# A change to a kernel

A Trainium2 kernel in Tile. Each change is traced through the code before it is run; then its result is given, and at the end why.

## The kernel

This version passes the check below. Parts that the changes do not touch are left out, as marked.

~~~python
import math
from contextlib import ExitStack
import concourse.bass as bass
import concourse.tile as tile
from concourse import bass_utils, mybir
from concourse._compat import with_exitstack
from concourse.masks import make_identity
F32 = mybir.dt.float32
F32R = mybir.dt.float32r
BF16 = mybir.dt.bfloat16
I32 = mybir.dt.int32
AF = mybir.ActivationFunctionType
ALU = mybir.AluOpType
AX = mybir.AxisListType
P = 128
T = 512
NT = T // P
DM = 256
NH0, HD0, CH = 16, 16, 64
NE, HF, TOPK = 8, 128, 2
DI, NS = 512, 16
NDI = DI // P
NHL, DH = 8, 64
HID = NHL * DH
# ... lines 25 to 34 stand in the diff
    B = a["x"].shape[0]
    N = B * NT
    MT = -(-(N * TOPK + NE - 1) // MG) * MG
    nc.scalar.preload_act_table_set("natural_log_exp_and_others")
    const = ctx.enter_context(tc.tile_pool(name="const", bufs=1))
    psum = {}
    dram = ctx.enter_context(tc.tile_pool(name="dram", bufs=1, space=bass.MemoryType.DRAM))
    def one(name, pool="one"):
        return psum[pool].tile([P, 512], F32, tag=pool, name=name)
    def two(name):
        return psum["two"].tile([P, 1024], F32, tag="two", name=name)
    def psum_pools(scope, layer, **banks):
        for k, n in banks.items():
            psum[k] = scope.enter_context(
                tc.tile_pool(name=f"ps_{k}{layer}", bufs=n, space=bass.MemoryType.PSUM)
            )
    def per_seq(tag, shape):
# ... lines 52 to 58 stand in the diff
    xr_d = per_seq("xr_d", [P, NT, DM])
# ... lines 60 to 67 stand in the diff
    sc_d = dram.tile([2 * B, T], F32, tag="sc_d", name="sc_d")
    s16 = const.tile([2 * B, T], F32, tag="s16", name="s16")
    cc = const.tile([P, B, NT, 1 + 2 * NS], F32, tag="cc", name="cc")
    cvals = (1e-6, 1e-5, math.log(HD0 ** -0.5), math.log(1.0 / (HD0 * HD0)))
    cst4 = const.tile([P, len(cvals)], F32, tag="cst4", name="cst4")
    for i, v in enumerate(cvals):
        nc.gpsimd.memset(cst4[:, i : i + 1], v)
    eps6, eps5, lnq, lnq2 = (cst4[:, i : i + 1] for i in range(len(cvals)))
    def split(hi, lo, src):
        nc.scalar.copy(hi, src)
        nc.vector.tensor_tensor(lo, src, hi, ALU.subtract)
    def mm3(ps, lhs, rhs, n=2):
        terms = [(h, l, k) for k in range(n) for h, l in ((0, 0), (0, 1), (1, 0))]
        for i, (h, l, k) in enumerate(terms):
            nc.tensor.matmul(ps, lhsT=lhs(h, k), rhs=rhs(l, k), start=(i == 0), stop=(i == len(terms) - 1))
# ... lines 83 to 96 left out
    def norm_stats(pool, src, tag):
# ... lines 98 to 102 left out
        rs = pool.tile([P, NT], F32, tag=f"{tag}_rs", name=f"{tag}_rs")
        nc.scalar.activation(rs, mv[:, :, 1], AF.Ln, bias=eps5)
        nc.scalar.activation(rs, rs, AF.Exp, scale=-0.5)
        return mv, rs
    def sigmoid(dst, src):
        nc.scalar.activation(dst, src, AF.Exp, scale=-1.0)
        nc.vector.tensor_scalar(dst, dst, SAT, None, ALU.min)
        nc.scalar.activation(dst, dst, AF.Ln, bias=1.0)
        nc.scalar.activation(dst, dst, AF.Exp, scale=-1.0)
    def transposed(name, src):
        for k in range(2):
            pt = one(f"{name}_{k}")
            for j in range(NT):
                nc.tensor.transpose(pt[:, j * P : (j + 1) * P], src[:, j, k * P : (k + 1) * P], ident)
            yield k, pt
    def run(streams):
        streams = [[0.0, s] for s in streams]
        while streams:
            s = min(streams, key=lambda s: s[0])
            f = next(s[1], None)
            if f is None:
# ... lines 124 to 129 stand in the diff
        wk = l0.enter_context(tc.tile_pool(name="l0w", bufs=2))
        big = l0.enter_context(tc.tile_pool(name="l0b", bufs=1))
        gates_scope = ExitStack()
        gp = gates_scope.enter_context(tc.tile_pool(name="l0g", bufs=2))
        stage = lambda n, name: gp.tile([P, n], F32, tag="stage", name=name)
        wgate = load_split("wgate", cst, stage)
        wqk = load_split("wqk", cst, stage)
        wvg = load_split("wvg", cst, stage)
        wo = load("wo", cst)
# ... lines 139 to 147 stand in the diff
            out=lblk, in_=lblk, pattern=[[-1, P]], compare_op=ALU.is_gt, fill=0.0, base=0, channel_multiplier=1
        )
        nc.gpsimd.memset(lblk[CH:P, 0:CH], 0.0)
        upper = cst.tile([P, P], F32, tag="upper", name="upper")
        nc.gpsimd.memset(upper, 1.0)
        nc.gpsimd.affine_select(
            out=upper, in_=upper, pattern=[[1, P]], compare_op=ALU.is_ge, fill=0.0, base=0, channel_multiplier=-1
        )
# ... lines 156 to 168 stand in the diff
        nc.vector.memset(onesb, 1.0)
        cones = cst.tile([P, 2], F32, tag="cones", name="cones")
        nc.gpsimd.memset(cones, 0.0)
        nc.gpsimd.memset(cones[0:CH, 0:1], 1.0)
        nc.gpsimd.memset(cones[CH:P, 1:2], 1.0)
        hmask = cst.tile([P, 8], F32, tag="hmask", name="hmask")
        nc.gpsimd.memset(hmask, 1.0)
        nc.gpsimd.affine_select(
            out=hmask, in_=hmask, pattern=[[-HD0, 8]], compare_op=ALU.is_ge, fill=0.0, base=0, channel_multiplier=1
        )
        nc.gpsimd.affine_select(
            out=hmask, in_=hmask, pattern=[[HD0, 8]], compare_op=ALU.is_ge, fill=0.0, base=HD0 - 1,
            channel_multiplier=-1,
        )
# ... lines 183 to 188 stand in the diff
        rows = cst.tile([P, TOPK, N], I32, tag="rows", name="rows")
# ... lines 190 to 207 stand in the diff
            nc.sync.dma_start(out=xnT_d[b], in_=xT.bitcast(F32))
            pg = one(f"pg{b}")
            mm3(pg[0 : NH0 + NE, :], lambda h, k: wgate[:, h, k, :], lambda h, k: xT[:, h, k, :])
            gT = gp.tile([NH0 + NE, T], F32, tag="gT", name=f"gT{b}")
            nc.scalar.copy(gT, pg[0 : NH0 + NE, :])
            pgt = one(f"pgt{b}")
            for j in range(NT):
                nc.tensor.transpose(
                    pgt[:, j * 24 : (j + 1) * 24], gT[:, j * P : (j + 1) * P], ident[0 : NH0 + NE, 0 : NH0 + NE]
# ... lines 217 to 227 left out
        def dispatch():
            with tc.tile_pool(name="disp", bufs=1) as dp:
                def small(shape, name, dt=F32):
                    return dp.tile(shape, dt, tag=name, name=name)
# ... lines 232 to 264 left out
                inc = small([P, NE, N], "inc")
# ... lines 266 to 269 left out
                i128 = small([P, N], "i128")
                nc.gpsimd.iota(i128, [[P, N]], base=0, channel_multiplier=0, allow_small_or_imprecise_dtypes=True)
                cmp = small([P, NE, N], "cmp")
                nc.vector.tensor_tensor(
                    cmp, inc[:, :, N - 1 : N].to_broadcast([P, NE, N]), i128[:, None, :].to_broadcast([P, NE, N]),
                    ALU.is_gt,
                )
                nt = small([P, NE], "nt")
                nc.vector.tensor_reduce(nt, cmp, AX.X, ALU.add)
                ends = small([P, NE], "ends")
                nc.vector.tensor_tensor_scan(ends, cont[:, 0, 1 : 1 + NE], nt, 0.0, ALU.mult, ALU.add)
# ... lines 281 to 291 stand in the diff
                nc.vector.tensor_scalar(sel, sel, -far, far, ALU.mult, ALU.add)
                nc.vector.tensor_tensor(pos, pos, sel, ALU.add)
                nc.vector.tensor_reduce(rowf[:, 0, :], pos, AX.X, ALU.min)
                nc.vector.tensor_copy(rows, rowf)
                for i in range(TOPK):
                    nc.vector.tensor_tensor(
                        ex, pos, rowf[:, i, :, None].to_broadcast([P, N, NE]), ALU.is_equal
                    )
                    nc.vector.tensor_tensor(ex, ex, sp[:, :, 0:NE], ALU.mult)
                    nc.vector.tensor_reduce(gates[:, i, :], ex, AX.X, ALU.add)
                it = small([P, MT], "it")
                nc.gpsimd.iota(it, [[1, MT]], base=0, channel_multiplier=0, allow_small_or_imprecise_dtypes=True)
                big_ = small([P, MT, NE], "big_")
                nc.vector.tensor_tensor(
                    big_, it[:, :, None].to_broadcast([P, MT, NE]), ends[:, None, :].to_broadcast([P, MT, NE]),
                    ALU.is_ge,
# ... lines 308 to 325 stand in the diff
                    )
                    apart(ins, "scatter")
        def apart(ins, key):
            tc.declare_no_dep(ins.ins, group=key, reason="rows of their own")
            tc.add_to_no_dep_group(key, ins.ins)
        def experts(g, mp):
            xs = mp.tile([P, MG, DM], F32, tag="xsr", name=f"xsr{g}")
            r0 = g * MG * P
            nc.sync.dma_start(out=xs, in_=xs_d[r0 : r0 + MG * P, :].rearrange("(q p) d -> p q d", p=P))
            ws = []
            for q in range(MG):
                i = g * MG + q
                w = mp.tile([P, 6 * HF], F32, tag="we", name=f"we{i}", bufs=2 * MG)
                nc.gpsimd.indirect_dma_start(
                    out=w, out_offset=None, in_=a["we"],
                    in_offset=bass.IndirectOffsetOnAxis(ap=wrow[:, i : i + 1], axis=0),
                )
                ws.append(w)
            xT = mp.tile([P, 2, T], F32, tag="xsT", name=f"xsT{g}")
# ... lines 345 to 368 left out
            ins = nc.sync.dma_start(out=ys_d[r0 : r0 + MG * P, :].rearrange("(q p) d -> p q d", p=P), in_=ys)
            apart(ins, "experts")
        def retention(b):
            xT = wk.tile([P, 2, 2, T], F32R, tag="xT", name=f"rxT{b}")
# ... lines 373 to 375 left out
            gtb = gt[:, b * NT : (b + 1) * NT, :]
# ... lines 377 to 381 left out
            nc.tensor.matmul(pd[:, 64:128], lhsT=ublk, rhs=gtf, start=True, stop=True)
            for j in range(NT):
                for hf in range(2):
                    o = 128 + (j * 2 + hf) * 2
                    nc.tensor.matmul(
                        pd[:, o : o + 2],
                        lhsT=gtrep[:, j, hf * 8 : (hf + 1) * 8, :].rearrange("p h d -> p (h d)"),
                        rhs=cones, start=True, stop=True,
                    )
            ed = wk.tile([P, 144], F32, tag="ed", name=f"ed{b}")
# ... lines 392 to 397 stand in the diff
                pp = one(f"pqk{b}_{i}", "proj")
                mm3(pp, lambda h, k: wqk[:, h, k, i * P : (i + 1) * P], lambda h, k: xT[:, h, k, :])
                nc.scalar.copy(dst[:, hf, :], pp)
            yield
            state = None
            for j in range(NT):
                n = f"{b}_{j}"
                j0 = j * P
                pvg, ptk = one(f"pvg{n}", "proj"), one(f"ptk{n}", "proj")
                mm3(pvg, lambda h, k: xT[:, h, k, j0 : j0 + P], lambda h, k: wvg[:, h, k, :])
                for i, src in enumerate((qT, kT)):
                    for hf in range(2):
                        o = (2 * i + hf) * P
                        nc.tensor.transpose(ptk[:, o : o + P], src[:, hf, j0 : j0 + P], ident)
                ssq = wk.tile([P, 3], F32, tag="ssq", name=f"ssq{n}")
                for i, src in enumerate((ptk[:, 0:DM], ptk[:, DM:512], pvg[:, 0:DM])):
# ... lines 414 to 429 stand in the diff
                kd = wk.tile([P, NH0, HD0], F32, tag="kd", name=f"kd{n}")
                nc.vector.tensor_tensor(
                    kd, ptk[:, DM:512].rearrange("p (h d) -> p h d", h=NH0),
# ... lines 433 to 477 stand in the diff
                    first = j == 0 and c == 0
                    if not first:
                        for hf in range(2):
                            nc.tensor.matmul(
                                po[cs, DM + hf * P : DM + (hf + 1) * P],
                                lhsT=qT[:, hf, j0 + c * CH : j0 + (c + 1) * CH],
                                rhs=state[:, hf, :], start=True, stop=True,
                            )
                    if not (j == NT - 1 and c == 1):
# ... lines 487 to 494 stand in the diff
                            new, pkv[:, 0:256].rearrange("p (f e) -> p f e", f=2),
                            bdm[:, None, :].to_broadcast([P, 2, P]), ALU.mult,
                        )
                        if not first:
                            for hf in range(2):
                                e = 128 + (j * 2 + hf) * 2 + c
                                nc.vector.scalar_tensor_tensor(
                                    new[:, hf, :], state[:, hf, :], ed[:, e : e + 1], new[:, hf, :],
                                    ALU.mult, ALU.add,
# ... lines 504 to 534 left out
        def finish(b, fp):
            x1 = fp.tile([P, NT, DM], F32, tag="x1", name=f"x1{b}", bufs=1)
            nc.sync.dma_start(out=x1, in_=xa_d[b])
            for j in range(NT):
                n = b * NT + j
                for i in range(TOPK):
                    ye = fp.tile([P, DM], F32, tag="ye", name=f"ye{n}_{i}", bufs=4)
                    nc.gpsimd.indirect_dma_start(
                        out=ye, out_offset=None, in_=ys_d,
                        in_offset=bass.IndirectOffsetOnAxis(ap=rows[:, i, n : n + 1], axis=0),
# ... lines 545 to 547 left out
            mv, rs = norm_stats(fp, x1, "ln1")
# ... lines 549 to 567 left out
            xT = fp.tile([P, 2, 2, T], F32R, tag="xn1T", name=f"xn1T{b}", bufs=1)
# ... lines 569 to 577 left out
            xd = fp.tile([P, NDI, T], F32, tag="xd", name=f"xd{b}", bufs=1)
# ... lines 579 to 600 left out
            ssm = fp.tile([1 + 2 * NS, T], F32, tag="ssm", name=f"ssm{b}", bufs=1)
            nc.scalar.copy(ssm, pss[0 : 1 + 2 * NS, :])
            nc.sync.dma_start(out=ssm_d[b], in_=ssm)
            dtb = fp.tile([P, T], F32, tag="dtb", name=f"dtb{b}", bufs=1)
            nc.sync.dma_start(out=dtb, in_=ssm_d[b][0:1, :].to_broadcast([P, T]))
            pc = one(f"pc{b}")
            for j in range(NT):
                nc.tensor.transpose(
                    pc[:, j * 33 : (j + 1) * 33], ssm[:, j * P : (j + 1) * P],
                    ident[0 : 1 + 2 * NS, 0 : 1 + 2 * NS],
# ... lines 611 to 633 stand in the diff
                e = fp.tile([P, T], F32, tag="e", name=f"e{b}_{i}")
                dl = fp.tile([P, T], F32, tag="dl", name=f"dl{b}_{i}")
                nc.scalar.activation(e, dtb, AF.Abs, **aff)
                nc.scalar.activation(e, e, AF.Exp, scale=-1.0)
                nc.scalar.activation(e, e, AF.Ln, bias=1.0)
                nc.scalar.activation(dl, dtb, AF.Relu, **aff)
                nc.vector.tensor_tensor(dl, dl, e, ALU.add)
                nc.sync.dma_start(out=delta_d[b][:, i, :], in_=dl)
                nc.vector.tensor_tensor(xd[:, i, :], xd[:, i, :], dl, ALU.mult)
            nc.sync.dma_start(out=u_d[b], in_=xd)
            yield
        lbias = cst.tile([P, 1], F32, tag="lbias", name="lbias")
        nc.vector.memset(lbias, 20.0 * math.log(2.0))
        for b in range(B):
            gate(b)
# ... lines 649 to 654 stand in the diff
              for g in range(MT // MG):
                experts(g, mp)
                yield 0.35 * (g + 1) / (MT // MG)
        def retention_stream():
            for b in range(B):
                for i, _ in enumerate(retention(b)):
                    yield (b + (i + 1) / 9) / B
        def finish_stream():
            yield 0.355
            fp = l0.enter_context(tc.tile_pool(name="l0f", bufs=2))
            for b in range(B):
                at = max(0.36 + 0.64 * b / B, (b + 1) / B + 1e-3)
# ... lines 667 to 670 left out
    R = 2 * B
    psum_pools(ctx, 1, one=2, score=2, flip=2, turn=2)
    cst = ctx.enter_context(tc.tile_pool(name="l1c", bufs=1))
    sp = ctx.enter_context(tc.tile_pool(name="l1s", bufs=1))
    up = ctx.enter_context(tc.tile_pool(name="l1u", bufs=2))
    aneg, wout, gl, gh = (load(k, cst) for k in ("alog", "wout", "gl", "gh"))
    nc.scalar.activation(aneg, aneg, AF.Exp)
    nc.vector.tensor_scalar(aneg, aneg, -1.0, None, ALU.mult)
    before = cst.tile([P, P], F32, tag="before", name="before")
    nc.gpsimd.memset(before, 1.0)
    nc.gpsimd.affine_select(
        out=before, in_=before, pattern=[[-1, P]], compare_op=ALU.is_gt, fill=0.0, base=0, channel_multiplier=1
    )
    das = []
    for i in range(2):
# ... lines 686 to 706 stand in the diff
        nc.gpsimd.affine_select(
            out=logk, in_=logk, pattern=[[0, 1]], compare_op=ALU.is_ge, fill=math.log(KQ), base=-B,
            channel_multiplier=1,
        )
        ca = cst.tile([R, 4], F32, tag="ca", name="ca")
        nsmax, ap, an, nmax = (ca[:, i : i + 1] for i in range(4))
        nc.vector.tensor_reduce(nsmax, s16, AX.X, ALU.max, negate=True)
        nc.vector.tensor_scalar(ap, logk, math.log(T), None, ALU.subtract)
        nc.vector.tensor_scalar(an, ap, -1.0, None, ALU.mult)
        for it in range(ITERS - 1):
            cx = cst.tile([R, T], F32, tag="cx", name=f"cx{it}", bufs=1)
            cs = up.tile([R, 1], F32, tag="cs", name=f"cs{it}")
# ... lines 719 to 722 left out
            nc.vector.tensor_scalar(ap, nmax, cs, logk, ALU.subtract, ALU.add)
            nc.vector.tensor_scalar(an, ap, -1.0, None, ALU.mult)
            yield (it + 1) / ITERS
        nc.vector.tensor_scalar(s16, s16, ap, 0.0, ALU.add, ALU.min)
        nc.scalar.activation(s16, s16, AF.Exp)
        nc.sync.dma_start(out=sc_d, in_=s16)
        psc = one("pscol")
        for j in range(NT):
            nc.tensor.transpose(psc[:, j * R : (j + 1) * R], s16[:, j * P : (j + 1) * P], ident[0:R, 0:R])
        nc.vector.tensor_copy(scol.rearrange("p j r -> p (j r)"), psc[:, 0 : NT * R])
# ... lines 733 to 786 stand in the diff
        nc.sync.dma_start(out=xT.bitcast(F32), in_=xrT_d[b])
        qT = ap.tile([P, NHL // 2, T], F32, tag="qT", name=f"lqT{b}")
        kT = ap.tile([P, NHL // 2, T], F32, tag="kT", name=f"lkT{b}")
        v = ap.tile([P, NT, HID], F32, tag="v", name=f"lv{b}")
        for i in range(NHL // 2):
            for dst, w, sc in ((qT, wql, DH ** -0.5), (kT, wkvl, 1.0)):
                pp = one(f"lpp{b}_{i}")
                mm3(pp, lambda h, k: w[:, h, k, i * P : (i + 1) * P], lambda h, k: xT[:, h, k, :])
                nc.scalar.activation(dst[:, i, :], pp, AF.Copy, scale=sc)
            yield at(0.05 * (i + 1))
        for j in range(NT):
            pv = one(f"lpv{b}_{j}")
# ... lines 799 to 805 stand in the diff
            pSs = [one(f"lps{n}_{r}", "score") for r in range(2)]
            for i in range(NHL // 2):
                for r in range(2):
                    rs = slice(r * DH, (r + 1) * DH)
                    nc.tensor.matmul(
                        pSs[r][:, i * P : (i + 1) * P], lhsT=qT[rs, i, js], rhs=kT[rs, i, js],
# ... lines 812 to 831 left out
            po = one(f"lpav{n}")
            for i in range(NHL // 2):
                for r in range(2):
                    c = (2 * i + r) * DH
                    nc.tensor.matmul(
                        po[r * DH : (r + 1) * DH, i * P : (i + 1) * P], lhsT=v[:, j, c : c + DH],
                        rhs=pnT[:, r, i, :], start=True, stop=True,
                    )
            oT = ap.tile([P, NHL // 2, P], F32, tag="oT", name=f"loT{n}", bufs=2)
            nc.scalar.copy(oT.rearrange("p i t -> p (i t)"), po)
            pl = one(f"lpl{b}_{j}")
            for i in range(NHL // 2):
# ... lines 844 to 852 stand in the diff
        row = ap.tile([P, T], F32, tag="row", name=f"row{b}")
        nc.sync.dma_start(out=row, in_=sc_d[b : b + 1, :].to_broadcast([P, T]))
        xr = ap.tile([P, NT, DM], F32, tag="res", name=f"hxr{b}")
        nc.sync.dma_start(out=xr, in_=xr_d[b])
        xT = ap.tile([P, 2, 2, T], F32R, tag="xrT", name=f"hxT{b}")
        nc.sync.dma_start(out=xT.bitcast(F32), in_=xrT_d[b])
# ... lines 859 to 879 left out
        for j in range(NT):
            ins = nc.gpsimd.indirect_dma_start(
                out=xq_d, out_offset=bass.IndirectOffsetOnAxis(ap=idx[:, j : j + 1], axis=0), in_=xr[:, j, :],
                in_offset=None, bounds_check=NQ - 1, oob_is_err=False,
# ... lines 884 to 895 left out
        qT = ap.tile([P, NHL // 2, T], F32, tag="qT", name=f"hqT{b}")
        kT = ap.tile([P, NHL // 2, T], F32, tag="kT", name=f"hkT{b}")
# ... lines 898 to 912 left out
        for i in range(NHL // 2):
            pTs = []
            for r in range(2):
                n = f"{b}_{i}_{r}"
                rs = slice(r * DH, (r + 1) * DH)
# ... lines 918 to 937 left out
            po = one(f"hpav{b}_{i}")
# ... lines 939 to 947 left out
        for s in range(2):
# ... lines 949 to 954 left out
            nc.scalar.copy(rout[:, s, :], pr[:, 0:DM])
        rout_d = dram.tile([NQ, DM], F32, tag=f"rout{b}", name=f"rout_d{b}")
        nc.sync.dma_start(out=rout_d.rearrange("(s p) d -> p s d", p=P), in_=rout)
        g = ap.tile([P, NT, DM], F32, tag="res", name=f"g{b}")
        nc.gpsimd.memset(g, 0.0)
        for j in range(NT):
            nc.gpsimd.indirect_dma_start(
                out=g[:, j, :], out_offset=None, in_=rout_d,
# ... lines 963 to 975 stand in the diff
            stage = lambda n, name: ap.tile([P, n], F32, tag="pnTh", name=name, bufs=2)
# ... lines 977 to 988 stand in the diff
    run([descent_stream(), ssm_stream(), attention_stream()])
def _layout(i):
    import numpy as np
    def rows(w):
        w = np.asarray(w)
# ... lines 994 to 996 left out
    up = [np.asarray(i[f"L0_ffn_{n}"]).reshape(NE, 2, P, HF).transpose(0, 2, 1, 3).reshape(NE * P, 2 * HF)
# ... lines 998 to 1040 left out
~~~

## The check

Each version is built for the chip and then run in the instruction-level simulator with its race detector on. The run must end, and the outputs must be finite and agree with the reference within bounds. A version can fail by a data race, a semaphore race, a deadlock, NaN or inf, wrong values, a read of memory that it has not written, or a refusal by the build. The simulator fills memory that was never written with NaN and refuses most reads of bytes that still belong to an earlier tile. Tile gives a tile its slot at its first write; tiles of one tag take their slots in the order in which the code first writes them, while other ready work may be reordered; a deadlock over slots is found when the kernel is built. The race detector takes semaphore waits and drains, with what follows from them, as order. Queue order serves between TensorE's matmuls and transposes, except in the row-tile case below; on another engine it does not order a compute instruction's write after an earlier compute instruction's read, whatever the distance. It also counts as data races, when nothing orders them, two engines on one PSUM bank and 32-partition quadrant, reads included; two matmuls from different row tiles of one tiling mode into one bank and quadrant; and two Pool instructions in which different Q7 cores both read or both write the same 16 partitions, the cores being counted from each operand's start partition. A wait on an engine's compute instruction covers its earlier compute instructions. Most reads of SBUF or PSUM bytes last written under another tensor's name are refused, padding included.

## Change 1, to the kernel above

~~~diff
--- before.py
+++ after.py
@@ -25,10 +25,10 @@
 NQ = 256
 KQ, KKV = 288.0, 512.0
 ITERS = 50
-BIG = 30000.0
+BIG = 32768.0
 SAT = 1.0e18
 MG = 4
-HP = 3000
+LEAD = 1.0
 @with_exitstack
 def fused_blocks_kernel(ctx: ExitStack, tc: tile.TileContext, a: dict, out: bass.AP):
     nc = tc.nc
@@ -52,7 +52,7 @@
         return [dram.tile(shape, F32, tag=f"{tag}{b}", name=f"{tag}{b}") for b in range(B)]
     ident = const.tile([P, P], F32, tag="ident", name="ident")
     make_identity(nc, ident)
-    xn_d = per_seq("xn_d", [P, NT, DM])
+    bc_d = per_seq("bc_d", [NT, 2, 2, NH0, CH])
     xnT_d = per_seq("xnT_d", [P, 2, 2, T])
     xa_d = per_seq("xa_d", [P, NT, DM])
     x1_d = per_seq("x1_d", [P, NT, DM])
@@ -60,8 +60,8 @@
     xrT_d = per_seq("xrT_d", [P, 2, 2, T])
     u_d = per_seq("u_d", [P, NDI, T])
     delta_d = per_seq("delta_d", [P, NDI, T])
-    y0_d = per_seq("y0_d", [P, NT, DI])
-    sz_d = per_seq("sz_d", [P, NT, DI])
+    dx_d = per_seq("dx_d", [P, NDI, T])
+    sz_d = per_seq("sz_d", [P, NDI, T])
     ssm_d = per_seq("ssm_d", [1 + 2 * NS, T])
     xs_d = dram.tile([MT * P, DM], F32, tag="xs_d", name="xs_d")
     ys_d = dram.tile([MT * P, DM], F32, tag="ys_d", name="ys_d")
@@ -124,6 +124,7 @@
                 streams.remove(s)
             else:
                 s[0] = f
+                streams.append(streams.pop(streams.index(s)))
     with ExitStack() as l0:
         psum_pools(l0, 0, one=2, dec=2, proj=2, o=2)
         cst = l0.enter_context(tc.tile_pool(name="l0c", bufs=1))
@@ -139,9 +140,6 @@
         win = load_split("win", cst, stage)
         tok = load_split("tok", cst, stage)
         convw, convb, wx, wdt, bdt, dpar = (load(k, cst) for k in ("convw", "convb", "wx", "wdt", "bdt", "dpar"))
-        diag = cst.tile([P, NDI, P], F32, tag="diag", name="diag")
-        for i in range(NDI):
-            nc.vector.tensor_scalar(diag[:, i, :], ident, dpar[:, i : i + 1], None, ALU.mult)
         lblk = cst.tile([P, P], F32, tag="lblk", name="lblk")
         nc.gpsimd.memset(lblk, 1.0)
         nc.gpsimd.affine_select(
@@ -156,13 +154,31 @@
         ublk = cst.tile([P, P], F32, tag="ublk", name="ublk")
         nc.gpsimd.tensor_copy(ublk, upper)
         nc.gpsimd.memset(ublk[0:CH, CH:P], 0.0)
-        tri = cst.tile([P, CH], F32, tag="tri", name="tri")
-        nc.gpsimd.tensor_copy(tri[0:CH, :], ublk[0:CH, 0:CH])
-        nc.gpsimd.tensor_copy(tri[CH:P, :], ublk[CH:P, CH:P])
-        mbias = cst.tile([P, CH], BF16, tag="mbias", name="mbias")
-        nc.vector.tensor_scalar(mbias, tri, -1.0, BIG, ALU.add, ALU.mult)
-        identb = cst.tile([P, P], BF16, tag="identb", name="identb")
-        nc.vector.tensor_copy(identb, ident)
+        mbias = cst.tile([P, CH], F32, tag="mbias", name="mbias")
+        nc.vector.tensor_scalar(mbias[CH:P, :], ublk[CH:P, CH:P], -1.0, BIG, ALU.add, ALU.mult)
+        lefts, rights = [], []
+        pick = cst.tile([P, P], F32, tag="pick", name="pick")
+        nc.gpsimd.memset(pick[32:CH, :], 0.0)
+        for c in range(2):
+            cs = slice(c * CH, (c + 1) * CH)
+            nc.vector.tensor_copy(pick[CH:P, cs], ident[CH:P, CH:P])
+            nc.vector.tensor_scalar(
+                pick[0:32, cs], ident[0:32, 16 + c : 17 + c].to_broadcast([32, CH]), ident[0:32, 18 + c : 19 + c],
+                None, ALU.add,
+            )
+        for i in range(2):
+            lt = cst.tile([P, NT, P], F32R, tag=f"left{i}", name=f"left{i}")
+            nc.gpsimd.tensor_copy(lt, pick[:, None, :].to_broadcast([P, NT, P]))
+            rt = cst.tile([P, NH0, CH], F32R, tag=f"right{i}", name=f"right{i}")
+            nc.gpsimd.tensor_scalar(
+                rt[0:CH], ident[0:CH, 0:NH0, None].to_broadcast([CH, NH0, CH]), -1.0, None, ALU.mult
+            )
+            nc.vector.tensor_scalar(
+                rt[32:CH], ident[32:CH, 32 : 32 + NH0, None].to_broadcast([32, NH0, CH]), -1.0, None, ALU.mult
+            )
+            nc.gpsimd.tensor_copy(rt[CH:P], mbias[CH:P, None, :].to_broadcast([CH, NH0, CH]))
+            lefts.append(lt)
+            rights.append(rt)
         ahead = cst.tile([P, P], BF16, tag="ahead", name="ahead")
         nc.vector.tensor_tensor(ahead, upper, ident, ALU.subtract)
         onesb = cst.tile([P, P], BF16, tag="onesb", name="onesb")
@@ -183,6 +199,8 @@
         bdmask = cst.tile([P, 8, HD0], F32, tag="bdmask", name="bdmask")
         nc.gpsimd.tensor_copy(bdmask, hmask[:, :, None].to_broadcast([P, 8, HD0]))
         bdm = bdmask.rearrange("p h e -> p (h e)")
+        qmask = cst.tile([P, 4], F32, tag="qmask", name="qmask")
+        nc.vector.tensor_tensor(qmask, hmask[:, 0:4], hmask[:, 4:8], ALU.add)
         gall = cst.tile([P, N, NH0 + NE], F32, tag="gall", name="gall")
         gt = cst.tile([P, N, NH0], F32, tag="gt", name="gt")
         gates = cst.tile([P, TOPK, N], F32, tag="gates", name="gates")
@@ -190,18 +208,17 @@
         wrow = cst.tile([P, MT], I32, tag="wrow", name="wrow")
         zero = cst.tile([P, DM], F32, tag="zero", name="zero")
         nc.gpsimd.memset(zero, 0.0)
-        nc.scalar.dma_start(
-            out=xs_d.rearrange("(t p) d -> p t d", p=P), in_=zero[:, None, :].to_broadcast([P, MT, DM])
-        )
+        pads = cst.tile([P, 2 * NE], I32, tag="pads", name="pads")
+        xns = []
         def gate(b):
-            xb = gp.tile([P, NT, DM], F32, tag="xb", name=f"xb{b}")
+            xb = gp.tile([P, NT, DM], F32, tag="xb", name=f"xb{b}", bufs=B)
+            xns.append(xb)
             nc.sync.dma_start(out=xb, in_=a["x"][b].rearrange("(j p) d -> p j d", p=P))
             mv, rs = norm_stats(gp, xb, "ln0")
             for j in range(NT):
                 nc.vector.tensor_scalar(
                     xb[:, j, :], xb[:, j, :], mv[:, j, 0:1], rs[:, j : j + 1], ALU.subtract, ALU.mult
                 )
-            nc.sync.dma_start(out=xn_d[b], in_=xb)
             xT = wk.tile([P, 2, 2, T], F32R, tag="xT", name=f"gxT{b}")
             for k, pt in transposed(f"xnTp{b}", xb):
                 split(xT[:, 0, k, :], xT[:, 1, k, :], pt)
@@ -281,11 +298,25 @@
                 base = small([P, NE], "base")
                 nc.vector.tensor_tensor(base, ends, nt, ALU.subtract)
                 nc.vector.tensor_scalar(base, base, float(P), None, ALU.mult)
+                ip = small([P, 1], "ip")
+                nc.gpsimd.iota(ip, [[0, 1]], base=0, channel_multiplier=1, allow_small_or_imprecise_dtypes=True)
+                far = float(1 << 20)
+                pad = small([P, 2 * NE], "pad")
+                lim = small([P, NE], "lim")
+                nc.vector.tensor_tensor(pad[:, 0:NE], base, inc[:, :, N - 1], ALU.add)
+                nc.vector.tensor_scalar(pad[:, 0:NE], pad[:, 0:NE], ip, None, ALU.add)
+                nc.vector.tensor_scalar(lim, ends, float(P), None, ALU.mult)
+                nc.vector.tensor_tensor(lim, pad[:, 0:NE], lim, ALU.is_ge)
+                nc.vector.scalar_tensor_tensor(pad[:, 0:NE], lim, far, pad[:, 0:NE], ALU.mult, ALU.add)
+                nc.vector.tensor_scalar(
+                    pad[:, NE : 2 * NE], ends[:, NE - 1 : NE].to_broadcast([P, NE]), float(P), ip, ALU.mult, ALU.add
+                )
+                nc.vector.tensor_tensor(pad[:, NE : 2 * NE], pad[:, NE : 2 * NE], i128[:, 0:NE], ALU.add)
+                nc.vector.tensor_copy(pads, pad)
                 nc.vector.tensor_tensor(inc, inc, tot, ALU.subtract)
                 nc.vector.tensor_tensor(inc, inc, base[:, :, None].to_broadcast([P, NE, N]), ALU.add)
                 pos = small([P, N, NE], "pos")
                 nc.vector.tensor_tensor(pos, within, inc.rearrange("p e n -> p n e"), ALU.add)
-                far = float(1 << 20)
                 nc.vector.tensor_tensor(pos, pos, sel, ALU.mult)
                 rowf = small([P, TOPK, N], "rowf")
                 nc.vector.tensor_reduce(rowf[:, 1, :], pos, AX.X, ALU.max)
@@ -308,18 +339,21 @@
                 )
                 et = small([P, MT], "et")
                 nc.vector.tensor_reduce(et, big_, AX.X, ALU.add)
-                ip = small([P, 1], "ip")
-                nc.gpsimd.iota(ip, [[0, 1]], base=0, channel_multiplier=1, allow_small_or_imprecise_dtypes=True)
                 nc.vector.tensor_scalar(et, et, float(NE - 1), float(P), ALU.min, ALU.mult)
                 nc.vector.tensor_scalar(wrow, et, ip, None, ALU.add)
+        def fill():
+            for i in range(2 * NE):
+                ins = nc.gpsimd.indirect_dma_start(
+                    out=xs_d, out_offset=bass.IndirectOffsetOnAxis(ap=pads[:, i : i + 1], axis=0), in_=zero,
+                    in_offset=None, bounds_check=MT * P - 1, oob_is_err=False,
+                )
+                apart(ins, "scatter")
         def scatter(b):
-            xn = gp.tile([P, NT, DM], F32, tag="xb", name=f"sxn{b}")
-            nc.sync.dma_start(out=xn, in_=xn_d[b])
             for j in range(NT):
                 n = b * NT + j
                 for i in range(TOPK):
                     xs = gp.tile([P, DM], F32, tag="xs", name=f"xs{n}_{i}", bufs=4)
-                    nc.vector.tensor_scalar(xs, xn[:, j, :], gates[:, i, n : n + 1], None, ALU.mult)
+                    nc.vector.tensor_scalar(xs, xns[b][:, j, :], gates[:, i, n : n + 1], None, ALU.mult)
                     ins = nc.gpsimd.indirect_dma_start(
                         out=xs_d, out_offset=bass.IndirectOffsetOnAxis(ap=rows[:, i, n : n + 1], axis=0), in_=xs,
                         in_offset=None,
@@ -392,6 +426,21 @@
             nc.scalar.activation(ed, pd[:, 0:144], AF.Exp)
             ekd = ed[:, 0:64].rearrange("p (j h) -> p j h", j=NT)
             eqd = ed[:, 64:128].rearrange("p (j h) -> p j h", j=NT)
+            left = lefts[b % 2]
+            pb = one(f"pb{b}", "o")
+            for j in range(NT):
+                nc.tensor.matmul(
+                    pb[0:NH0, j * P : (j + 1) * P], lhsT=gtb[:, j, :], rhs=ublk, start=True, stop=True,
+                )
+            pbj = pb[0:NH0, :].rearrange("h (j t) -> h j t", j=NT)
+            nc.scalar.copy(left[0:NH0], pbj)
+            nc.vector.tensor_tensor(left[32 : 32 + NH0], pbj, left[0:NH0], ALU.subtract)
+            for i in range(2):
+                for c in range(2):
+                    nc.sync.dma_start(
+                        out=bc_d[b][:, i, c].rearrange("j h i -> h j i"),
+                        in_=left[32 * i : 32 * i + NH0, :, c * CH : (c + 1) * CH].bitcast(F32),
+                    )
             qT = wk.tile([P, 2, T], F32, tag="qT", name=f"rqT{b}", bufs=1)
             kT = wk.tile([P, 2, T], F32, tag="kT", name=f"rkT{b}", bufs=1)
             for i, (dst, hf) in enumerate(((qT, 0), (qT, 1), (kT, 0), (kT, 1))):
@@ -414,16 +463,14 @@
                     junk = wk.tile([P, DM], F32, tag="junk", name=f"junk{n}_{i}", bufs=1)
                     nc.scalar.activation(junk, src, AF.Square, accum_out=ssq[:, i : i + 1])
                 nc.scalar.activation(ssq, ssq, AF.Ln, scale=1.0 / DM, bias=eps6)
-                rr = wk.tile([P, 6], F32, tag="rr", name=f"rr{n}")
-                rv, rq2, rqb, rvc = rr[:, 0:1], rr[:, 1:2], rr[:, 2:3], rr[:, 4:6]
+                rr = wk.tile([P, 4], F32, tag="rr", name=f"rr{n}")
+                rv, rq2, rqb = rr[:, 0:1], rr[:, 1:2], rr[:, 2:3]
                 nc.vector.tensor_tensor(rv, ssq[:, 1:2], ssq[:, 2:3], ALU.add)
                 nc.scalar.activation(rv, rv, AF.Exp, scale=-0.5)
                 nc.scalar.activation(rq2, ssq[:, 0:1], AF.Exp, scale=-1.0, bias=lnq2)
                 nc.vector.tensor_scalar(rqb, ssq[:, 0:1], -0.5, lnq, ALU.mult, ALU.add)
-                nc.vector.tensor_scalar(rvc, cones, rv, None, ALU.mult)
-                vz = wk.tile([P, 2, DM], F32, tag="vz", name=f"vz{n}")
-                for c in range(2):
-                    nc.scalar.activation(vz[:, c, :], pvg[:, 0:DM], AF.Copy, scale=rvc[:, c : c + 1])
+                v = wk.tile([P, DM], F32, tag="v", name=f"rv{n}")
+                nc.scalar.activation(v, pvg[:, 0:DM], AF.Copy, scale=rv)
                 sg = wk.tile([P, DM], F32, tag="sg", name=f"sg{n}")
                 sigmoid(sg, pvg[:, DM:512])
                 nc.vector.tensor_tensor(sg, sg, pvg[:, DM:512], ALU.mult)
@@ -433,45 +480,47 @@
                     ekd[:, j, :, None].to_broadcast([P, NH0, HD0]), ALU.mult,
                 )
                 kdf = kd.rearrange("p h d -> p (h d)")
-                rg = wk.tile([P, NH0, CH], F32, tag="rg", name=f"rg{n}", bufs=1)
-                nc.gpsimd.tensor_tensor(
-                    rg, gtb[:, j, :, None].to_broadcast([P, NH0, CH]),
-                    tri[:, None, :].to_broadcast([P, NH0, CH]), ALU.mult,
+                right = rights[j % 2]
+                nc.sync.dma_start(
+                    out=right[16:20].rearrange("k h i -> k (h i)").bitcast(F32),
+                    in_=bc_d[b][j].rearrange("l c h i -> (l c) (h i)"),
                 )
                 dec = wk.tile([P, NH0, CH], F32, tag="dec", name=f"dec{n}")
                 decf = dec.rearrange("p h i -> p (h i)")
-                for hf in range(2):
-                    pdec = one(f"pdec{n}_{hf}", "dec")
-                    o = pdec.rearrange("p (h i) -> p h i", h=8)
-                    nc.tensor.matmul(o, lhsT=lblk, rhs=rg[:, hf * 8 : (hf + 1) * 8, :], start=True, stop=False)
+                for r in range(2):
+                    pdec = one(f"pdec{n}_{r}", "dec")
                     nc.tensor.matmul(
-                        o, lhsT=identb, rhs=mbias[:, None, :].to_broadcast([P, 8, CH]), start=False, stop=True
-                    )
-                    nc.scalar.activation(decf[:, hf * 512 : (hf + 1) * 512], pdec, AF.Exp)
-                qbd = wk.tile([P, 2, 8, P], F32, tag="qbd", name=f"qbd{n}")
+                        pdec.rearrange("p (f n) -> p f n", f=2), lhsT=left[:, j, :],
+                        rhs=right.rearrange("k (f r q) i -> k r f (q i)", f=2, r=2)[:, r], start=True, stop=True,
+                    )
+                    nc.scalar.activation(decf[:, r * 512 : (r + 1) * 512], pdec, AF.Exp)
+                qbd = wk.tile([P, 2, 4, P], F32, tag="qbd", name=f"qbd{n}")
                 nc.gpsimd.tensor_tensor(
-                    qbd, qT[:, :, None, j0 : j0 + P].to_broadcast([P, 2, 8, P]),
-                    hmask[:, None, :, None].to_broadcast([P, 2, 8, P]), ALU.mult,
-                )
-                for hf in range(2):
-                    pat = one(f"pat{n}_{hf}", "dec")
+                    qbd, qT[:, :, None, j0 : j0 + P].to_broadcast([P, 2, 4, P]),
+                    qmask[:, None, :, None].to_broadcast([P, 2, 4, P]), ALU.mult,
+                )
+                pats = [one(f"pat{n}_{r}", "dec") for r in range(2)]
+                for f in range(2):
                     for c in range(2):
                         cs = slice(c * CH, (c + 1) * CH)
-                        nc.tensor.matmul(
-                            pat[cs, :].rearrange("p (h i) -> p h i", h=8),
-                            lhsT=kT[:, hf, j0 + c * CH : j0 + (c + 1) * CH], rhs=qbd[:, hf, :, cs], start=True,
-                            stop=True,
-                        )
-                    dh = decf[:, hf * 512 : (hf + 1) * 512]
-                    nc.vector.tensor_tensor(dh, dh, pat, ALU.mult)
+                        for r in range(2):
+                            rs = slice(r * CH, (r + 1) * CH)
+                            nc.tensor.matmul(
+                                pats[r][cs, f * 256 : (f + 1) * 256].rearrange("p (q i) -> p q i", q=4),
+                                lhsT=kT[rs, f, j0 + c * CH : j0 + (c + 1) * CH], rhs=qbd[rs, f, :, cs], start=True,
+                                stop=True,
+                            )
+                for r in range(2):
+                    dh = decf[:, r * 512 : (r + 1) * 512]
+                    nc.vector.tensor_tensor(dh, dh, pats[r], ALU.mult)
                 yield
                 po = one(f"po{n}", "o")
                 for h in range(NH0):
                     for c in range(2):
                         cs = slice(c * CH, (c + 1) * CH)
                         nc.tensor.matmul(
-                            po[cs, h * HD0 : (h + 1) * HD0], lhsT=dec[:, h, :],
-                            rhs=vz[:, c, h * HD0 : (h + 1) * HD0], start=True, stop=True,
+                            po[cs, h * HD0 : (h + 1) * HD0], lhsT=dec[cs, h // 4 % 2 * 8 + h // 8 * 4 + h % 4, :],
+                            rhs=v[cs, h * HD0 : (h + 1) * HD0], start=True, stop=True,
                         )
                 for c in range(2):
                     cs = slice(c * CH, (c + 1) * CH)
@@ -487,8 +536,8 @@
                         pkv = one(f"pkv{n}_{c}", "o")
                         for hf in range(2):
                             nc.tensor.matmul(
-                                pkv[:, hf * P : (hf + 1) * P], lhsT=kdf[:, hf * P : (hf + 1) * P],
-                                rhs=vz[:, c, hf * P : (hf + 1) * P], start=True, stop=True,
+                                pkv[:, hf * P : (hf + 1) * P], lhsT=kdf[cs, hf * P : (hf + 1) * P],
+                                rhs=v[cs, hf * P : (hf + 1) * P], start=True, stop=True,
                             )
                         new = wk.tile([P, 2, P], F32, tag="state", name=f"state{n}_{c}", bufs=3)
                         nc.vector.tensor_tensor(
@@ -611,23 +660,18 @@
                 )
             nc.vector.tensor_copy(cc[:, b].rearrange("p j s -> p (j s)"), pc[:, 0 : NT * 33])
             yield
-            for j in range(NT):
-                n = f"{b}_{j}"
-                pdx = one(f"pdx{n}")
-                for i in range(NDI):
-                    nc.tensor.matmul(
-                        pdx[:, i * P : (i + 1) * P], lhsT=xd[:, i, j * P : (j + 1) * P], rhs=diag[:, i, :],
-                        start=True, stop=True,
-                    )
-                y0 = fp.tile([P, DI], F32, tag="y0", name=f"y0{n}")
-                nc.scalar.copy(y0, pdx)
-                nc.sync.dma_start(out=y0_d[b][:, j, :], in_=y0)
+            for i in range(NDI):
+                n = f"{b}_{i}"
+                dx = fp.tile([P, T], F32, tag="dx", name=f"dx{n}")
+                nc.scalar.activation(dx, xd[:, i, :], AF.Copy, scale=dpar[:, i : i + 1])
+                nc.sync.dma_start(out=dx_d[b][:, i, :], in_=dx)
                 pz = one(f"pz{n}")
-                mm3(pz, lambda h, k: xT[:, h, k, j * P : (j + 1) * P], lambda h, k: win[:, h, k, DI : 2 * DI])
-                sz = fp.tile([P, DI], F32, tag="sz", name=f"sz{n}")
+                c = DI + i * P
+                mm3(pz, lambda h, k: win[:, h, k, c : c + P], lambda h, k: xT[:, h, k, :])
+                sz = fp.tile([P, T], F32, tag="sz", name=f"sz{n}")
                 sigmoid(sz, pz)
                 nc.vector.tensor_tensor(sz, sz, pz, ALU.mult)
-                nc.sync.dma_start(out=sz_d[b][:, j, :], in_=sz)
+                nc.sync.dma_start(out=sz_d[b][:, i, :], in_=sz)
                 yield
             for i in range(NDI):
                 aff = dict(scale=wdt[:, i : i + 1], bias=bdt[:, i : i + 1])
@@ -649,6 +693,7 @@
         dispatch()
         for b in range(B):
             scatter(b)
+        fill()
         gates_scope.close()
         def expert_stream():
             with tc.tile_pool(name="l0m", bufs=2) as mp:
@@ -686,21 +731,22 @@
         da = sp.tile([P, NDI, T], F32, tag=f"da{i}", name=f"da{i}")
         nc.gpsimd.memset(da[:, :, 0:1], 0.0)
         das.append(da)
+    sums = list(x1_d)
+    added = [0] * B
+    def take(b, pool, name, **kw):
+        acc = pool.tile([P, NT, DM], F32, name=name, **kw)
+        nc.sync.dma_start(out=acc, in_=sums[b])
+        sums[b] = None
+        return acc
+    def give(b, acc):
+        added[b] += 1
+        if added[b] == 3:
+            nc.sync.dma_start(out=out[b].rearrange("(j p) d -> p j d", p=P), in_=acc)
+        else:
+            sums[b] = dram.tile([P, NT, DM], F32, tag=f"sum{b}_{added[b]}", name=f"sum{b}_{added[b]}")
+            nc.sync.dma_start(out=sums[b], in_=acc)
     scol = cst.tile([P, NT, R], F32, tag="scol", name="scol")
     ssel = cst.tile([P, NT, R], F32, tag="ssel", name="ssel")
-    sums = [[x1_d[b]] for b in range(B)]
-    def contribute(b, add):
-        n = f"{b}_{len(sums[b])}"
-        acc = up.tile([P, NT, DM], F32, tag="acc", name=f"acc{n}", bufs=1)
-        nc.sync.dma_start(out=acc, in_=sums[b][-1])
-        for j in range(NT):
-            add(j, acc[:, j, :])
-        if len(sums[b]) == 3:
-            nc.sync.dma_start(out=out[b].rearrange("(j p) d -> p j d", p=P), in_=acc)
-        else:
-            o = dram.tile([P, NT, DM], F32, tag=f"sum{n}", name=f"sum{n}")
-            nc.sync.dma_start(out=o, in_=acc)
-            sums[b].append(o)
     def descent():
         logk = cst.tile([R, 1], F32, tag="logk", name="logk")
         nc.gpsimd.memset(logk, math.log(KKV))
@@ -733,54 +779,73 @@
         nc.vector.tensor_scalar(ssel, scol, -1.0, 1.0, ALU.mult, ALU.add)
         nc.vector.tensor_tensor(ssel, ssel, scol, ALU.add)
         yield 1.0
-    def state_space(b):
-        at = lambda f: (b + f) / B
+    def scan_load(b):
         u = sp.tile([P, NDI, T], F32, tag="u", name=f"u{b}", bufs=2)
         nc.sync.dma_start(out=u, in_=u_d[b])
         delta = sp.tile([P, NDI, T], F32, tag="delta", name=f"delta{b}", bufs=2)
         nc.sync.dma_start(out=delta, in_=delta_d[b])
         y = sp.tile([P, NT, DI], F32, tag="y", name=f"y{b}", bufs=2)
-        nc.sync.dma_start(out=y, in_=y0_d[b])
-        for s in range(NS):
-          with tc.high_priority(offset=HP):
-            n = f"{b}_{s}"
-            bt = up.tile([P, T], F32, tag="bt", name=f"bt{n}", bufs=2)
-            nc.sync.dma_start(out=bt, in_=ssm_d[b][1 + s : 2 + s, :].to_broadcast([P, T]))
-            da = das[s % 2]
+        return u, delta, y
+    def scan_state(b, s, u, delta, y):
+        n = f"{b}_{s}"
+        bt = up.tile([P, T], F32, tag="bt", name=f"bt{n}", bufs=2)
+        nc.sync.dma_start(out=bt, in_=ssm_d[b][1 + s : 2 + s, :].to_broadcast([P, T]))
+        da = das[s % 2]
+        for i in range(NDI):
+            nc.scalar.activation(da[:, i, 1:T], delta[:, i, 1:T], AF.Exp, scale=aneg[:, i, s : s + 1])
+        hb = up.tile([P, NDI, T], F32, tag="hb", name=f"hb{n}")
+        nc.gpsimd.tensor_tensor(hb, u, bt[:, None, :].to_broadcast([P, NDI, T]), ALU.mult)
+        hf = hb.rearrange("p i t -> p (i t)")
+        nc.vector.tensor_tensor_scan(hf, da.rearrange("p i t -> p (i t)"), hf, 0.0, ALU.mult, ALU.add)
+        for j in range(NT):
+            ph = one(f"ph{n}_{j}", "turn")
             for i in range(NDI):
-                nc.scalar.activation(
-                    da[:, i, 1:T], delta[:, i, 1:T], AF.Exp, scale=aneg[:, i, s : s + 1]
-                )
-            hb = up.tile([P, NDI, T], F32, tag="hb", name=f"hb{n}")
-            nc.gpsimd.tensor_tensor(hb, u, bt[:, None, :].to_broadcast([P, NDI, T]), ALU.mult)
-            hf = hb.rearrange("p i t -> p (i t)")
-            nc.vector.tensor_tensor_scan(hf, da.rearrange("p i t -> p (i t)"), hf, 0.0, ALU.mult, ALU.add)
+                nc.tensor.transpose(ph[:, i * P : (i + 1) * P], hb[:, i, j * P : (j + 1) * P], ident)
+            c = cc[:, b, j, 1 + NS + s : 2 + NS + s]
+            if s:
+                nc.vector.scalar_tensor_tensor(y[:, j, :], ph, c, y[:, j, :], ALU.mult, ALU.add)
+            else:
+                nc.vector.tensor_scalar(y[:, j, :], ph, c, None, ALU.mult)
+    def scan_end(b, y):
+        while sums[b] is None:
+            yield
+        xl = take(b, up, f"xl{b}", tag="xl", bufs=1)
+        for i in range(NDI):
+            n = f"{b}_{i}"
+            dx, sz = (up.tile([P, T], F32, tag="ep", name=f"{k}l{n}", bufs=2) for k in ("dx", "sz"))
+            nc.sync.dma_start(out=dx, in_=dx_d[b][:, i, :])
+            nc.sync.dma_start(out=sz, in_=sz_d[b][:, i, :])
+            pt = one(f"pyt{n}", "turn").rearrange("p (j t) -> p j t", j=NT)
+            yi = y[:, :, i * P : (i + 1) * P]
             for j in range(NT):
-                ph = one(f"ph{n}_{j}", "turn")
-                for i in range(NDI):
-                    nc.tensor.transpose(ph[:, i * P : (i + 1) * P], hb[:, i, j * P : (j + 1) * P], ident)
-                nc.vector.scalar_tensor_tensor(
-                    y[:, j, :], ph, cc[:, b, j, 1 + NS + s : 2 + NS + s], y[:, j, :], ALU.mult, ALU.add
-                )
-            yield at(0.06 * (s + 1))
-        def add(j, acc):
-            n = f"{b}_{j}"
-            sz = up.tile([P, DI], F32, tag="sz", name=f"szl{n}")
-            nc.sync.dma_start(out=sz, in_=sz_d[b][:, j, :])
-            nc.vector.tensor_tensor(y[:, j, :], y[:, j, :], sz, ALU.mult)
-            pt = one(f"pyt{n}", "turn")
-            for i in range(NDI):
-                nc.tensor.transpose(pt[:, i * P : (i + 1) * P], y[:, j, i * P : (i + 1) * P], ident)
-            yT = up.tile([P, NDI, P], F32, tag="yT", name=f"yT{n}")
-            nc.scalar.copy(yT.rearrange("p i t -> p (i t)"), pt)
+                nc.tensor.transpose(pt[:, j, :], yi[:, j, :], ident)
+            nc.vector.tensor_tensor(yi, pt, dx.rearrange("p (j t) -> p j t", j=NT), ALU.add)
+            nc.gpsimd.tensor_tensor(yi, yi, sz.rearrange("p (j t) -> p j t", j=NT), ALU.mult)
+            yield
+        for j in range(NT):
             pf = one(f"pf{b}_{j}", "turn")
             for i in range(NDI):
                 nc.tensor.matmul(
-                    pf[:, 0:DM], lhsT=yT[:, i, :], rhs=wout[:, i, :], start=(i == 0), stop=(i == NDI - 1)
-                )
-            nc.vector.tensor_tensor(acc, acc, pf[:, 0:DM], ALU.add)
-        contribute(b, add)
-        yield at(1.0)
+                    pf[:, 0:DM], lhsT=y[:, j, i * P : (i + 1) * P], rhs=wout[:, i, :], start=(i == 0),
+                    stop=(i == NDI - 1),
+                )
+            nc.vector.tensor_tensor(xl[:, j, :], pf[:, 0:DM], xl[:, j, :], ALU.add)
+            yield
+        give(b, xl)
+    def ssm_stream():
+        ends = iter(())
+        tiles = scan_load(0)
+        for b in range(B):
+            for s in range(NS):
+                scan_state(b, s, *tiles)
+                if s == NS // 2 and b + 1 < B:
+                    ahead = scan_load(b + 1)
+                next(ends, None)
+                yield (b + (s + 1) / NS) / B
+            ends = scan_end(b, tiles[2])
+            tiles = ahead
+        for _ in ends:
+            yield math.inf
     def light(b, wp, ap, wql, wkvl, wol):
         at = lambda f: (b + f) / B
         xT = ap.tile([P, 2, 2, T], F32R, tag="xrT", name=f"lxT{b}")
@@ -799,7 +864,9 @@
             mm3(pv, lambda h, k: xT[:, h, k, j * P : (j + 1) * P], lambda h, k: wkvl[:, h, k, HID : 2 * HID])
             nc.scalar.copy(v[:, j, :], pv)
         yield at(0.25)
-        res = ap.tile([P, NT, DM], F32, tag="res", name=f"lres{b}")
+        while sums[b] is None:
+            yield math.inf
+        res = take(b, ap, f"lres{b}", tag="res")
         for j in range(NT):
             n = f"{b}_{j}"
             js = slice(j * P, (j + 1) * P)
@@ -844,9 +911,9 @@
                 nc.tensor.matmul(
                     pl[:, 0:DM], lhsT=oT[:, i, :], rhs=wol[:, i, :], start=(i == 0), stop=(i == NHL // 2 - 1)
                 )
-            nc.scalar.copy(res[:, j, :], pl[:, 0:DM])
+            nc.vector.tensor_tensor(res[:, j, :], pl[:, 0:DM], res[:, j, :], ALU.add)
             yield at(0.25 + 0.18 * (j + 1))
-        contribute(b, lambda j, acc: nc.vector.tensor_tensor(acc, acc, res[:, j, :], ALU.add))
+        give(b, res)
         yield at(1.0)
     def heavy(b, wp, ap, wqh, wkh, wvh, woh):
         at = lambda f: (b + f) / B
@@ -963,13 +1030,15 @@
                 in_offset=bass.IndirectOffsetOnAxis(ap=idx[:, j : j + 1], axis=0), bounds_check=NQ - 1,
                 oob_is_err=False,
             )
-        def add(j, acc):
-            nc.vector.scalar_tensor_tensor(acc, g[:, j, :], ssel[:, j, b : b + 1], acc, ALU.mult, ALU.add)
-        contribute(b, add)
+        while sums[b] is None:
+            yield math.inf
+        acc = take(b, ap, f"acc{b}", tag="acc")
+        for j in range(NT):
+            nc.vector.scalar_tensor_tensor(
+                acc[:, j, :], g[:, j, :], ssel[:, j, b : b + 1], acc[:, j, :], ALU.mult, ALU.add
+            )
+        give(b, acc)
         yield at(1.0)
-    def ssm_stream():
-        for b in range(B):
-            yield from state_space(b)
     def attention_stream():
         ap = ctx.enter_context(tc.tile_pool(name="l1a", bufs=1))
         with tc.tile_pool(name="l1l", bufs=1) as wp:
@@ -977,12 +1046,12 @@
             ws = load_split("wql", wp, stage, gl), load_split("wkvl", wp, stage, gl), load("wol", wp)
             for b in range(B):
                 for f in light(b, wp, ap, *ws):
-                    yield f * 0.45
+                    yield f * 0.45 * LEAD
         with tc.tile_pool(name="l1h", bufs=1) as wp:
             ws = [load_split(k, wp, stage, gh) for k in ("wqh", "wkh", "wvh")] + [load("woh", wp)]
             for b in range(B):
                 for f in heavy(b, wp, ap, *ws):
-                    yield 0.45 + f * 0.55
+                    yield (0.45 + f * 0.55) * LEAD
     def descent_stream():
         for f in descent():
             yield f * 0.35
~~~

### Trace

1. The diff, hunk by hunk.
- Constants: BIG 32768, LEAD added, HP removed.
- DRAM: xn_d out, bc_d [NT,2,2,NH0,CH] in, y0_d replaced by dx_d, sz_d turned channel-major.
- run: the chosen stream rotates to the tail.
- Constants in l0: diag, tri and identb out; pick, lefts and rights (F32R) in; mbias becomes F32 on 64..127; qmask added.
- gate/scatter: xb gets bufs=B and is kept in xns; the zero DMA over xs_d is replaced by pads and fill.
- retention: pb, bc_d round trip, a one-matmul pdec, 64-row pats, po and pkv, v for vz.
- finish: dx on ScalarE, sz channel-major.
- Layer 1: take/give for sums, scan split into load/state/end, light and heavy accumulate into taken tiles.

2. Is every byte of left and right written? pick rows 0..31 come from tensor_scalar, 32..63 from the memset, 64..127 from ident, for both column halves. left copies all of it. right rows 0..63 come from GpSimd, 32..63 are rewritten by VectorE, 64..127 come from mbias[CH:P], the only half of mbias written and the only half read. No gap.

3. Does the decay product match? pick row 16+c and row 18+c are 1 in chunk c's columns. The load `"l c h i -> (l c) (h i)"` into right[16:20] puts (l0,c0),(l0,c1),(l1,c0),(l1,c1) on rows 16,17,18,19. These agree. Rows 0..15 of left hold b hi, 32..47 b lo; right holds -1 on the matching diagonals (ident columns 0..15 and 32..47). Rows 64..127 give mbias[64+k,i], 0 for k<=i, else -32768, exact as a power of two. The sum is b(i)-b(k) plus mask, b being the inclusive in-chunk sum by ublk. The old lblk times tri product summed over the same terms. Rows 20..31 and 48..63 are zero on both sides.

4. Head order. rhs `"k (f r q) i -> k r f (q i)"` has h = 8f+4r+q, so dec slot is 8r+4f+q. `h // 4 % 2 * 8 + h // 8 * 4 + h % 4`: h=0 gives 0; h=5 gives 8+0+1=9; h=15 gives 8+4+3=15. pats[r] columns f*256+q*64+i equal decf's r*512 block. qmask[p,q] is 1 where p//16 mod 4 = q; rs selects heads 4r..4r+3 of half f. Correct.

5. Do row tiles meet in one bank and quadrant? pats[r] receives only rows rs of its own r, and two live tiles have separate banks. In po, c=0 uses rows 0..63 into partitions 0..63, c=1 rows 64..127 into 64..127: quadrants differ. The following matmul with `qT[:, hf, ...]` has 128 rows, another tiling mode, so queue order holds. pkv for one c uses only rows cs; the next pkv is another tile, whose slot comes after the VectorE read. Each matmul has start and stop, so a cleared bit, which the Trainium skill's PSUM page places per bank and quadrant, loses no open sum.

6. Slots. dec: pdec r0, r1, then pats 0, 1, first written in that order (f=0, c=0, r=0 then 1), each after an Exp that frees a slot. o: pb is read by ScalarE and then VectorE, the second depending on left from the first, so no simultaneous bank access; po plus one pkv fit two banks, and pkv c=1 follows the release of c=0.

7. Operands. left[32:48] takes PSUM partition 0 and SBUF partition 0, starts at 32; one PSUM input. GpSimd operands are all SBUF. Pool cores, within each tensor: rt[CH:P] and rt[0:CH] write disjoint partitions; mbias[CH:P] is read twice from the same start, hence by the same cores; ident is read at start 0 in both trips. Across tensors, the copies into lt (start 0) and rt[CH:P] (start 64) write partitions 64..127 with different cores, so they need an order from Tile. pick's memset from 32 is followed by a full read, a true dependency that Tile tracks. The DMA writing rows 16..19 by bitcast has the form of the xT load.

8. Is xs_d fully written? Per expert, pad = base+count+p; those >= ends*128 gain 2^20 and fall to bounds_check. A count of 300: nt=3, rows 300..383 are kept, p=84..127 dropped. Tail: N=4B, MT=roundup4(8B+7)=8B+8, ends at least 2N=8B, so at most 8 tiles remain and `i128[:, 0:NE]` gives eight. This needs N>=8; B is in no printed line. inc is read before `inc, inc, tot` changes it; far and ip now precede use. Scatter and fill rows are disjoint, so the no-dep group is truthful.

9. xns: with bufs=B each xb survives until scatter, before gates_scope.close(). Added space is 4 KiB times (B-2) while wk loses qbd 8, rg 4 and vz/v 2 KiB; lefts and rights add 12. A full total cannot be formed.

10. finish: dx is taken from xd before `xd[:, i, :], dl, ALU.mult`. pz now has win as stationary and xT as moving, [channel, T], matching sz_d [P,NDI,T].

11. Scan: y at s=0 is written by tensor_scalar for all four j, later s accumulate. In scan_end, pt[:, j, :] is [channel, time]; dx and sz have that layout; y's block (j,i) then holds the transposed value, used as lhsT with wout[:, i]. ep: dx, sz in order over two slots, freed per i. y(b+2) is first written after scan_end(b) is done.

12. Could scan_end(b) be dropped unfinished, since `ends` is replaced after 16 next calls? It needs 9 when it never waits. It waits only while another holds sums[b]. heavy takes and gives without a yield. light(b) holds during 0.45*(b+0.25..0.97)/B, before (b+1)/B where scan_end(b) starts. So 9 suffice. heavy may yield inf while scan_end holds b; it holds no sums entry then, so ssm goes on, and at the end both are inf and rotation alternates them. `tiles = ahead` is bound for B>=2. Three gives per b: the third writes out.

13. Expert and finish order: the last expert yield 0.35 is below 0.355, so mp closes before fp opens; rotation only affects ties. descent ends at 0.35, before heavy at 0.45.

14. Weighing: no fault was followed to a failure. The riskiest new access is the 64-row matmuls into po and pats; it is closed by `po[cs, ...]` with `dec[cs, ...]` (own quadrants) and by pats[r] per row tile. Residual doubt: B, space, and unseen users of removed names. The forecast is a pass.

Verdict before the run: it passes the check (chance of passing: 75 in 100).

### Result

The version passed the check.

## Why change 1 passed

A near version produced NaN or inf:

~~~text
NonfiniteError: sc_d_156 has 65536 nan elements, 100%
~~~

From that version to this one:

~~~diff
--- before.py
+++ after.py
@@ -29,5 +29,5 @@
 SAT = 1.0e18
 MG = 4
-LEAD = 0.7
+LEAD = 1.0
 @with_exitstack
 def fused_blocks_kernel(ctx: ExitStack, tc: tile.TileContext, a: dict, out: bass.AP):
~~~

The near version shows one place where the change can break: the trace order of `descent()` and `heavy()`, whose streams are handed to `run`, which always resumes the stream with the smallest progress value. `descent` writes `nc.sync.dma_start(out=sc_d, in_=s16)` after its loop, when it is resumed at 49/50 of 0.35, that is 0.343. `heavy` reads it in `in_=sc_d[b : b + 1, :].to_broadcast([P, T])`.

Here `light` ends at `f * 0.45 * LEAD`, 0.45 with LEAD 1.0. The attention stream is therefore resumed into `heavy` only after the descent stream has passed 0.343, and the write is traced before every read. Tile derives the dependency from that order.

The near version differs only in `LEAD = 0.7`. Light then ends at 0.315, below 0.343, so the first `heavy` is traced while `sc_d` has no writer. Tile does not order that read after a write that comes later in the trace, and the simulator's fill of unwritten memory fits the message, "sc_d_156 has 65536 nan elements, 100%". The message does not name the reader, but 65536 is 128 times 512, the size of the `row` load's broadcast to `[P, T]`, which fits that load. The schedule numbers come from the code, and the NaN fill from the check's rules. The kernel before the change had the plain factor 0.45, the same margin.

On a chip. No chip run of this version is shown, and a pass in the simulator leaves that open.

The trace in hindsight. The forecast was right. Step 13 decided it: "descent ends at 0.35, before heavy at 0.45" is the order the near version breaks, though the step does not name `sc_d` or the 0.343 at which its write is traced. Step 14 instead ranked the 64-row matmuls as the riskiest access; steps 4 and 5 do close them from the printed lines. The nine resumptions of `scan_end` recount as four, four and one, within the sixteen available. Step 8's claim that scatter and fill rows are disjoint rests partly on the left-out lines that form `inc`. The result settles the open doubts for the shapes checked: space, unseen users of removed names, and a B large enough for `i128[:, 0:NE]`.

To carry over. When a change scales the progress values of interleaved generator streams, compare the value at which the writer of each shared buffer is traced with the value at which its first reader is resumed.
